# A change to a kernel

A Trainium2 kernel in raw Bass. Each change is traced through the code before it is run; then its result is given, and at the end why.

## The inputs

From the reference program:

~~~python
kernel_name = 'mk_vit_tower_d2_tok_img256_r4_b7e58d'
~~~

The reference program's inputs, by name, type and shape:

~~~text
x: float32 [8, 3, 128, 128]
L0_tok_Wp: float32 [768, 64]
L0_tok_bp: float32 [64]
L0_tok_W1: float32 [2, 64]
L0_tok_b1: float32 [64]
L0_tok_W2: float32 [64, 64]
L0_tok_b2: float32 [64]
L0_attn_gamma: float32 [64]
L0_attn_beta: float32 [64]
L0_attn_Wq: float32 [64, 256]
L0_attn_Wk: float32 [64, 256]
L0_attn_Wv: float32 [64, 256]
L0_attn_Wg: float32 [64, 256]
L0_attn_bg: float32 [256]
L0_attn_Wo: float32 [256, 64]
L0_attn_bo: float32 [64]
L0_ffn_Wr: float32 [64, 64]
L0_ffn_br: float32 [64]
L0_ffn_W1: float32 [64, 64, 128]
L0_ffn_b1: float32 [64, 128]
L0_ffn_W2: float32 [64, 128, 64]
L0_ffn_b2: float32 [64, 64]
L1_attn_W1: float32 [64, 64]
L1_attn_W2: float32 [64, 64]
L1_attn_bias: float32 [64]
L1_attn_memory_weights: float32 [41, 64]
L1_ffn_route_id: int32 [64]
L1_ffn_Wi: float32 [128, 64]
L1_ffn_bi: float32 [128]
L1_ffn_Wr: float32 [2, 16, 128, 128]
L1_ffn_br: float32 [2, 16, 128]
L1_ffn_Ws: float32 [2, 1, 128, 128]
L1_ffn_bs: float32 [2, 1, 128]
L1_ffn_Wo: float32 [64, 128]
L1_ffn_bo: float32 [64]
~~~

## The kernel

This version passes the check below. Parts that the changes do not touch are left out, as marked.

~~~python
from contextlib import ExitStack
import concourse.bass as bass
from concourse import mybir
F32 = mybir.dt.float32
F32R = mybir.dt.float32r
BF16 = mybir.dt.bfloat16
I32 = mybir.dt.int32
U32 = mybir.dt.uint32
ALU = mybir.AluOpType
ACT = mybir.ActivationFunctionType
AX = mybir.AxisListType
P = 128
B, CH, IMG, PATCH = 8, 3, 128, 16
NP = IMG // PATCH
T = NP * NP
N = B * T
J = N // P
TJ = T // J
D = 64
HEADS, HC = 8, 32
E, HID = 64, 128
TAPS = 40
PAIRS = TAPS // 2 + 1
NL, NE = 2, 16
EPS = 1e-5
SCALE = 1.0 / (HC ** 0.5) / (T ** 0.5)
POS = dict(grid=(3, N), pos_w1=(3, D))
EARLY = dict(ident=(P, P), fold=(P, D), pos_w2=(D + 2, D), gamma=(P, 1), beta=(P, 1),
             bg=(P, HEADS), expert_no=(P, E), off_head=(D, D), part_no=(P, 1), bo_row=(P, D))
LATE = dict(route=(P, T), wr=(D + 1, E), b1_t=(HID, E), b2e=(E, D), w2c=(P, D), mw_t=(P, PAIRS + 1), w1c=(D, D),
            bias_row=(P, D), wi_t=(D, HID), bi=(HID, 1), bs=(HID, NL), ws=(HID, NL * HID), br=(NE, NL * HID),
            wo2_t=(HID, D), bo2_row=(P, D))
KB = CH * PATCH * PATCH // P
PAIR_BANKS = (3, 5, 6, 4, 1, 7)
RING = len(PAIR_BANKS)
SUM_PAIR = E // 2 - RING
SUM_BANK = PAIR_BANKS[SUM_PAIR % RING]
PE_PAIRS = 11
HALVES = (slice(0, N // 2), slice(N // 2, N))
X2_BANKS, X3_BANKS, X4_BANKS = (4, 6), (1, 4), (5, 6)
O_BANKS = (7, 6, 1, 4)
WI_BANKS = (1, 4)
FFN_BANKS = (7, 0)
GATE_STEP = 4
TURN_STEP = 3
PEELED = 2
WARM = dict(start=9, embedding=3, norm_0=9, turned_0=4, softmax=1, att_turned=3, gating=1, norm_1=6,
            turned_1=4, norm_2=10, turned_2=2, filter=1, norm_3=2, turned_3=1, layer=4)
def build_tower(nc, I, out):
    with ExitStack() as ctx:
        def sb(name, shape, dt=F32):
            return ctx.enter_context(nc.sbuf_tensor(name, shape, dt))
        def sem(name):
            return ctx.enter_context(nc.semaphore(name))
        bank = [ctx.enter_context(nc.psum_tensor(f"bank{i}", [P, 512], F32)) for i in range(8)]
        gates_dram = nc.dram_tensor("gates_dram", (E, N), F32, kind="Internal")
# ... lines 57 to 59 left out
        def part(tile, table, name):
            at = 0
            for n, (rows, cols) in table.items():
                if n == name:
                    return tile[0:rows, at:at + cols]
                at += cols
        ident = part(early, EARLY, "ident")
# ... lines 67 to 78 left out
        wr = part(late, LATE, "wr")
        b1_t = part(late, LATE, "b1_t")
        b2e = part(late, LATE, "b2e")
# ... lines 82 to 92 left out
        wide = sb("wide", [P, 8 * N])
# ... lines 94 to 100 left out
        h1 = sb("h1", [P, J, D])
# ... lines 102 to 129 left out
        o4 = gexp
        wo_diag = sb("wo_diag", [P, HEADS, J * D])
        x2_one = sb("x2_one", [D + 1, N])
        x_ab = sb("x_ab", [P, 2, N], F32R)
        w1_raw = sb("w1_raw", [P, E // 2, HID])
        w1_hl = sb("w1_hl", [P, E, HID], F32R)
        w2e = sb("w2e", [HID, E, D])
        top8 = sb("top8", [P, J, 8])
        top_i = sb("top_i", [P, J, 8], U32)
# ... lines 139 to 144 left out
        comb = sb("comb", [P, J, E])
        gates_sb = room[:, 0:RING * N].rearrange("p (i n) -> p i n", i=RING)
        c_t = room[0:D, 9 * N:10 * N]
        hb = wide[:, 0:4 * N].rearrange("p (u n) -> p u n", u=4)
        prod = wide[:, 4 * N:6 * N].rearrange("p (i n) -> p i n", i=2)
        half = sb("half", [P, N])
        mw_rel = sb("mw_rel", [P, PAIRS])
# ... lines 152 to 156 left out
        route_f = sb("route_f", [P, NP, B])
        route_x = sb("route_x", [P, N])
        mask_t = sb("mask_t", [NE, N])
        wr_t = w1_raw
        ws_t = sb("ws_t", [HID, NL, HID])
        x4_t = room[0:D, 8 * N:9 * N]
        hf = wide[:, 4 * N:7 * N].rearrange("p (l n) -> p l n", l=NL + 1)
        hm = wide[:, 0:4 * N].rearrange("p (u n) -> p u n", u=4)
        dma = {n: sem("dma_" + n) for n in ("pos", "early", "late", "wp", "qkvg", "wo", "w2e", "wr_t", "gates_out", "out")}
        dma_x = [sem(f"dma_x{k}") for k in range(KB // 2)]
        dma_gates = [sem(f"dma_gates{u}") for u in range(RING)]
        dma_w1 = [sem(f"dma_w1_{k}") for k in range(8)]
        zeroed = sem("zeroed")
        pool_step = sem("pool_step")
        dve_step = sem("dve_step")
# ... lines 172 to 194 left out
        h1_made = sem("h1_made")
        x2_turned = sem("x2_turned")
        x2_kept = sem("x2_kept")
        x_split = sem("x_split")
        x_high = sem("x_high")
        ws_kept = sem("ws_kept")
        wr_summed = sem("wr_summed")
        logit_made = sem("logit_made")
# ... lines 203 to 205 left out
        comb_ready = sem("comb_ready")
        c_turned = sem("c_turned")
        c_kept = sem("c_kept")
        w1_split = sem("w1_split")
        h_made = sem("h_made")
        h_relu = sem("h_relu")
        out_made = sem("out_made")
        prod_ready = sem("prod_ready")
        acc_ready = sem("acc_ready")
        logits_read = sem("logits_read")
# ... lines 216 to 238 left out
        def _(sp):
            sp.dma_start(wp[:, :, :], I["wp"]).then_inc(dma["wp"], 16)
            for k in range(KB // 2):
                sp.dma_start(patches[:, 2 * k:2 * k + 2, :], I["patches"][:, 2 * k:2 * k + 2, :]).then_inc(dma_x[k], 16)
            sp.dma_start(early[:, :], I["early"]).then_inc(dma["early"], 16)
            sp.dma_start(w_qkvg[:, :, :, :], I["qkvg"]).then_inc(dma["qkvg"], 16)
            def load_w1(k):
                if k >= 4:
                    sp.wait_ge(w1_split, k - 3)
                for r in range(2):
                    sp.dma_start(w1_raw[r * D:(r + 1) * D, (k % 4) * 8:(k % 4 + 1) * 8, :],
                                 I["w1"][:, 8 * k:8 * k + 8, :]).then_inc(dma_w1[k], 16)
            for k in range(4):
                load_w1(k)
            sp.dma_start(wo_diag[:, :, :], I["wo_diag"]).then_inc(dma["wo"], 16)
            sp.dma_start(late[:, :], I["late"]).then_inc(dma["late"], 16)
            sp.dma_start(w2e[:, :, :], I["w2e"]).then_inc(dma["w2e"], 16)
            for k in range(4, 8):
                load_w1(k)
            def spread(i, u, used):
                if used is not None:
                    sp.wait_ge(prod_ready, used)
                for r in range(2):
                    sp.dma_start(gates_sb[r * D:(r + 1) * D, u, :],
                                 gates_dram.ap()[bass.ds(i * 2 + r, 1), :].to_broadcast([D, N])).then_inc(dma_gates[u], 16)
            sp.wait_ge(c_kept, 1)
            sp.dma_start(gates_dram.ap(), c_t[:, :]).then_inc(dma["gates_out"], 16)
            sp.wait_ge(dma["gates_out"], 16)
            for i in range(RING):
                spread(i, i, None)
            sp.wait_ge(w1_split, 8)
            sp.dma_start(wr_t[:, :, :], I["wr_t"]).then_inc(dma["wr_t"], 16)
            with sp.Fori(1, E // 2 // RING) as g:
                for u in range(RING):
                    spread(g * RING + u, u, g * RING + (u - RING + 1))
            for i in range(E // 2 // RING * RING, E // 2):
                spread(i, i % RING, i - RING + 1)
            sp.wait_ge(h4_ready, 1)
            sp.dma_start(out, h4[:, :, :]).then_inc(dma["out"], 16)
            sp.wait_ge(dma["out"], 16)
        @block.gpsimd
        def _(pool):
            steps = [0]
            def kept(ins):
                steps[0] += 1
                ins.then_inc(pool_step, 1)
                pool.wait_ge(pool_step, steps[0])
            filled = [0]
            def fill(tile, value):
                filled[0] += 1
                nc.gpsimd.memset(tile, value).then_inc(zeroed, 1)
                pool.wait_ge(zeroed, filled[0])
            fill(zeros[:, :], 0.0)
            fill(pos_hid[D:D + 2, :], 1.0)
            fill(eps[:, 0:1], EPS)
            fill(eps[:, 1:2], EPS * EPS)
            fill(x2_one[D:D + 1, :], 1.0)
            fill(xp[D:P, 0:B], 0.0)
            def split_w1(k):
                es = slice(k * E // 8, (k + 1) * E // 8)
                raw = slice((k % 4) * 8, (k % 4 + 1) * 8)
                pool.wait_ge(dma_w1[k], 32)
                kept(nc.gpsimd.tensor_scalar(w1_hl[:, es, :], w1_raw[:, raw, :], 1.0, 0.0, ALU.mult, ALU.add))
                nc.gpsimd.tensor_tensor(w1_hl[D:P, es, :], w1_raw[D:P, raw, :], w1_hl[D:P, es, :].bitcast(F32),
                                        ALU.subtract).then_inc(w1_split, 1)
                pool.wait_ge(w1_split, k + 1)
            pool.wait_ge(dma["late"], 16)
            kept(nc.gpsimd.tensor_tensor(mw_rel[:, :], mw_t[:, 0:PAIRS], mw_t[:, PAIRS:PAIRS + 1].to_broadcast([P, PAIRS]), ALU.subtract))
            kept(nc.gpsimd.tensor_tensor(wc[:, :, :], mw_rel[:, 0:PE_PAIRS].unsqueeze(2).to_broadcast([P, PE_PAIRS, D]),
                                         w2c.unsqueeze(1).to_broadcast([P, PE_PAIRS, D]), ALU.mult))
            kept(nc.gpsimd.tensor_copy(wc[0:D, 0, :], w1c))
            nc.gpsimd.tensor_tensor(w_total[:, :], mw_t[0:D, PAIRS:PAIRS + 1].to_broadcast([D, D]), w2c[0:D],
                                    ALU.mult).then_inc(wc_ready, 1)
            pool.wait_ge(wc_ready, 1)
            for k in range(8):
                split_w1(k)
            pool.wait_ge(dma["wr_t"], 16)
            pool.wait_ge(ws_kept, 1)
            for q in range(NL * NE // 4):
                ns = slice(4 * q, 4 * q + 4)
                nc.gpsimd.tensor_tensor(wr_t[:, ns, :], wr_t[:, ns, :], ws_t[:, q // (NE // 4), :].unsqueeze(1).to_broadcast([HID, 4, HID]),
                                        ALU.add).then_inc(wr_summed, 1)
                pool.wait_ge(wr_summed, q + 1)
        @block.scalar
        def _(act):
            A = nc.scalar.activation
            def root(n, scale, which):
                act.wait_ge(var_ready, J * (n + 1))
                A(std[:, :], mean_var[:, :, 1], ACT.Sqrt, bias=eps[:, which:which + 1], scale=scale).then_inc(std_ready, 1)
            def load_table(func, k):
                A(table_turn[:, k:k + 1], eps[:, 0:1], func).then_inc(table_step, 1)
            act.dma_start(pos_table[:, :], I["pos"]).then_inc(dma["pos"], 16)
            act.wait_ge(zeroed, 6)
            load_table(ACT.Sqrt, 0)
            act.wait_ge(pos_made, 1)
            A(pos_hid[0:D, :], bank[3][0:D, :], ACT.Relu).then_inc(pos_relu, 1)
            act.wait_ge(emb_made, 1)
            for cols in HALVES:
                A(emb_half[:, cols], bank[0][:, cols], ACT.Copy).then_inc(emb_kept, 1)
            root(0, 1.0 + EPS, 1)
            load_table(ACT.Exp, 1)
            act.wait_ge(x1_turned, 1)
            A(mn_t[:, :, :].rearrange("p q n -> p (q n)"), bank[4][:, 0:2 * P], ACT.Identity, bias=beta, scale=gamma).then_inc(mn_a, 1)
            act.wait_ge(x_norm, 1)
            for h in range(HEADS):
                act.wait_ge(proj_made, 1 + h // 4)
                A(gexp[:, h, :, :].rearrange("p l b -> p (l b)"), bank[6 + h // 4][:, (h % 4) * P:(h % 4 + 1) * P], ACT.Exp,
                  bias=neg_bg[:, h:h + 1], scale=-1.0).then_inc(proj_act, 1)
            for m, dst in enumerate((q4, k4, v4)):
                for r in range(2):
                    act.wait_ge(proj_made, 3 + 2 * m + r)
                    A(dst[:, :, 4 * r:4 * r + 4, :].rearrange("p l h b -> p h l b"),
                      bank[2 * m + r][:, :].rearrange("p (h l b) -> p h l b", h=4, b=B), ACT.Copy).then_inc(proj_act, 1)
            act.wait_ge(sm_bias_ready, 1)
            A(sm_exp[:, :], sm[:, :], ACT.Exp, bias=sm_bias[:, 0:1], scale=SCALE, accum_out=sm_sum[:, 0:1]).then_inc(sm_exp_ready, 1)
            for k in (0, 2):
                act.wait_ge(vt_made, k + 1)
                A(vt[:, 4 * k:4 * k + 4, :].rearrange("p l c -> p (l c)"), bank[1 + k][0:D, :], ACT.Copy).then_inc(vt_act, 1)
            act.wait_ge(table_step, 1)
            load_table(ACT.Sqrt, 0)
            root(1, 1.0, 0)
            act.wait_ge(table_step, 2)
            load_table(ACT.Exp, 1)
            act.wait_ge(x_norm, 2)
            A(h1[:, :, :].rearrange("p j d -> p (j d)"), bank[3][:, 0:J * D], ACT.Copy).then_inc(h1_kept, 1)
            for k, cols in enumerate(HALVES):
                act.wait_ge(x2_turned, k + 1)
                A(x_ab[:, 0, cols], bank[X2_BANKS[k]][:, HALVES[0]], ACT.Copy).then_inc(x_high, 1)
            for k, cols in enumerate(HALVES):
                act.wait_ge(x_split, k + 1)
                A(x2_one[0:D, cols], bank[X2_BANKS[k]][0:D, HALVES[0]], ACT.Copy).then_inc(x2_kept, 1)
            act.wait_ge(dma["late"], 16)
            def relu(e, u, pairs_out):
                act.wait_ge(h_made, e + 1)
                if pairs_out is not None:
                    act.wait_ge(out_made, pairs_out)
                A(hb[:, u, :], bank[(0, 2)[u % 2]][:, :], ACT.Relu, bias=b1_t[:, bass.ds(e, 1)]).then_inc(h_relu, 1)
            for e in range(4 * PEELED):
                if e == GATE_STEP:
                    act.wait_ge(gap_ready, 1)
                    A(gap_exp[:, :], gap[:, :], ACT.Exp).then_inc(gap_exp_ready, 1)
                if e == 2 * TURN_STEP + 1:
                    act.wait_ge(c_turned, 1)
                    A(c_t[:, :], bank[1][0:D, :], ACT.Copy).then_inc(c_kept, 1)
                relu(e, e % 4, e // 2 - 1 if e >= 4 else None)
            with act.Fori(PEELED, E // 4) as g:
                for u in range(4):
                    relu(g * 4 + u, u, g * 2 + (u // 2 - 1))
            act.wait_ge(table_step, 3)
            load_table(ACT.Sqrt, 0)
            root(2, 1.0, 0)
            for k, cols in enumerate(HALVES):
                act.wait_ge(x3_turned, k + 1)
                A(xp[0:D, cols], bank[X3_BANKS[k]][0:D, HALVES[0]], ACT.Copy).then_inc(xp_top, 1)
            act.wait_ge(conv_made, 1)
            for cols in HALVES:
                A(half[:, cols], bank[2][:, cols], ACT.Copy).then_inc(conv_kept, 1)
            root(3, 1.0, 0)
            for k, cols in enumerate(HALVES):
                act.wait_ge(x4_turned, k + 1)
                A(x4_t[:, cols], bank[X4_BANKS[k]][0:D, HALVES[0]], ACT.Copy).then_inc(x4_kept, 1)
            for k, cols in enumerate(HALVES):
                act.wait_ge(ffn_made, k + 1)
                A(hf[:, 0, cols], bank[WI_BANKS[k]][:, cols], ACT.Relu, bias=bi[:, 0:1]).then_inc(ffn_relu, 1)
            for l in range(NL):
                act.wait_ge(hm_used, (l + 1) * NE)
                for cols in HALVES:
                    A(hf[:, l + 1, cols], bank[FFN_BANKS[l]][:, cols], ACT.Relu, bias=bs[:, l:l + 1]).then_inc(ffn_relu, 1)
        @block.vector
        def _(dve):
            V = nc.vector
            steps = [0]
            def count(ins):
                steps[0] += 1
                ins.then_inc(dve_step, 1)
            def settle():
                dve.wait_ge(dve_step, steps[0])
            def kept(ins):
                count(ins)
                settle()
            def res(b):
                return bank[b][:, 0:J * D].rearrange("p (j d) -> p j d", j=J)
            def keep(n, b, bias, dst):
                V.tensor_tensor(dst[:, :, :], res(b), bias.unsqueeze(1).to_broadcast([P, J, D]), ALU.add).then_inc(h_kept, 1)
            def layer_norm(n, src, dst):
                for j in range(J):
                    count(V.bn_stats(stats[:, j, :], src[:, j, :]))
                settle()
                for j in range(J):
                    V.bn_aggr(mean_var[:, j, :], stats[:, j, :]).then_inc(var_ready, 1)
                dve.wait_ge(var_ready, J * (n + 1))
                kept(V.tensor_tensor(centred[:, :, :], src, mean_var[:, :, 0:1].to_broadcast([P, J, D]), ALU.subtract))
                dve.wait_ge(std_ready, n + 1)
                kept(V.reciprocal(rstd[:, :], std[:, :]))
                V.tensor_tensor(dst, centred[:, :, :], rstd[:, :].unsqueeze(2).to_broadcast([P, J, D]), ALU.mult).then_inc(x_norm, 1)
            dve.wait_ge(dma["early"], 16)
            kept(V.tensor_scalar(neg_bg[:, :], bg, -1.0, None, ALU.mult))
            dve.wait_ge(tok_made, 1)
# ... lines 437 to 443 left out
            kept(V.tensor_reduce(sm_max[:, :], sm[:, :], AX.X, ALU.max))
            V.tensor_scalar(sm_bias[:, :], sm_max[:, :], -SCALE, None, ALU.mult).then_inc(sm_bias_ready, 1)
            dve.wait_ge(sm_exp_ready, 1)
            kept(V.reciprocal(sm_rec[:, :], sm_sum[:, :]))
            V.tensor_scalar(att[:, :], sm_exp[:, :], sm_rec[:, 0:1], None, ALU.mult).then_inc(att_ready, 1)
            dve.wait_ge(vt_made, 2)
            V.tensor_copy(vt[:, 4:8, :].rearrange("p l c -> p (l c)"), bank[2][0:D, :]).then_inc(vt_dve, 1)
# ... lines 451 to 454 left out
            for k in range(4):
                dve.wait_ge(o_made, k + 1)
                ls = slice(4 * k, 4 * k + 4)
                V.tensor_tensor(o4[:, :, ls, :], bank[O_BANKS[k]][:, 0:4 * D].rearrange("p (l h b) -> p h l b", h=HEADS, b=B),
                                g4[:, :, ls, :], ALU.mult).then_inc(o_gated, 1)
            dve.wait_ge(h1_made, 1)
            dve.wait_ge(x1_turned, 1)
            layer_norm(1, res(3), xn[:, :, :])
            for k, cols in enumerate(HALVES):
                dve.wait_ge(x_high, k + 1)
                V.tensor_tensor(x_ab[:, 1, cols], bank[X2_BANKS[k]][:, HALVES[0]], x_ab[:, 0, cols].bitcast(F32), ALU.subtract).then_inc(x_split, 1)
            dve.wait_ge(logit_made, 1)
            for j in range(J):
                count(V.max(top8[:, j, :], bank[7][:, j * E:(j + 1) * E]))
            settle()
            V.tensor_tensor(gap[:, :], top8[:, :, 1], top8[:, :, 0], ALU.subtract).then_inc(gap_ready, 1)
            for j in range(J):
                V.max_index(top_i[:, j, :], top8[:, j, :], bank[7][:, j * E:(j + 1) * E]).then_inc(logits_read, 1)
            dve.wait_ge(logits_read, J)
            kept(V.tensor_copy(top_f[:, :, :].rearrange("p k j -> p j k"), top_i[:, :, 0:2]))
            kept(V.tensor_tensor(chosen[:, :, :, :], top_f[:, :, :].unsqueeze(3).to_broadcast([P, 2, J, E]),
# ... lines 476 to 479 left out
            kept(V.tensor_tensor(gate[:, 1, :], gate[:, 0, :], gap_exp[:, :], ALU.mult))
            kept(V.tensor_tensor(chosen[:, :, :, :], chosen[:, :, :, :], gate[:, :, :].unsqueeze(3).to_broadcast([P, 2, J, E]), ALU.mult))
            V.tensor_tensor(comb[:, :, :], chosen[:, 0, :, :], chosen[:, 1, :, :], ALU.add).then_inc(comb_ready, 1)
            dve.wait_ge(dma["late"], 16)
            kept(V.tensor_copy(route_f[:, :, :], route.rearrange("p (b y) -> p y b", b=B)))
            kept(V.tensor_copy(route_x[:, :].rearrange("p (y x b) -> p y x b", y=NP, b=B),
                               route_f[:, :, :].unsqueeze(2).to_broadcast([P, NP, NP, B])))
            V.tensor_scalar(mask_t[:, :], route_x[0:NE, :], part_no, None, ALU.is_equal).then_inc(mask_ready, 1)
            V.tensor_tensor(ws_t[:, :, :], ws.rearrange("p (l o) -> p l o", l=NL), ident.unsqueeze(1).to_broadcast([P, NL, P]),
                            ALU.add).then_inc(ws_kept, 1)
            def gated(i, u, times, k):
                dve.wait_ge(out_made, i + 1)
                dve.wait_ge(dma_gates[u], times * 32)
                V.tensor_tensor(prod[:, k, :], bank[PAIR_BANKS[u]][:, :], gates_sb[:, u, :], ALU.mult).then_inc(prod_ready, 1)
            def summed(i, k):
                dve.wait_ge(prod_ready, i + 1)
                dve.wait_ge(acc_ready, i)
                V.tensor_tensor(half[:, :], half[:, :], prod[:, k, :], ALU.add).then_inc(acc_ready, 1)
            gated(0, 0, 1, 0)
            dve.wait_ge(prod_ready, 1)
            V.tensor_copy(half[:, :], prod[:, 0, :]).then_inc(acc_ready, 1)
            for i in range(1, RING):
                gated(i, i, 1, i % 2)
                summed(i, i % 2)
            with dve.Fori(1, E // 2 // RING) as g:
                for u in range(RING):
                    gated(g * RING + u, u, g + 1, u % 2)
                    summed(g * RING + u, u % 2)
            for i in range(E // 2 // RING * RING, E // 2 - 1):
                gated(i, i % RING, i // RING + 1, i % 2)
                summed(i, i % 2)
            i, u = E // 2 - 1, (E // 2 - 1) % RING
            dve.wait_ge(out_made, i + 1)
            dve.wait_ge(dma_gates[u], (i // RING + 1) * 32)
            for cols in HALVES:
                V.tensor_tensor(prod[:, 1, cols], bank[PAIR_BANKS[u]][:, cols], gates_sb[:, u, cols], ALU.mult).then_inc(prod_ready, 1)
            dve.wait_ge(t3_made, 1)
            layer_norm(2, res(SUM_BANK), xn[:, :, :])
            keep(2, SUM_BANK, bias_row, h2b)
            for k in range(2):
                dve.wait_ge(x3_turned, k + 1)
                V.tensor_copy(xp[D:P, B + k * N // 2:B + (k + 1) * N // 2], bank[X3_BANKS[k]][D:P, HALVES[0]]).then_inc(xp_low, 1)
            dve.wait_ge(xp_top, 2)
            V.tensor_reduce(total[:, :], xp[0:D, 0:N].rearrange("p (t b) -> p b t", b=B), AX.X, ALU.add).then_inc(total_ready, 1)
            dve.wait_ge(wc_ready, 1)
            dve.wait_ge(xp_low, 2)
            for i in range(PE_PAIRS, PAIRS):
                rows, lag, r = P if i < PAIRS - 1 else D, 2 * i * B, i % 2
                sums = x_taps[0:rows, r, lag:N]
                if i < PE_PAIRS + 2:
                    V.tensor_scalar(sums, xp[0:rows, 0:N - lag], mw_rel[0:rows, i:i + 1], None, ALU.mult).then_inc(taps_ready, 1)
                else:
                    dve.wait_ge(taps_ready, i - PE_PAIRS - 1)
                    V.scalar_tensor_tensor(sums, xp[0:rows, 0:N - lag], mw_rel[0:rows, i:i + 1], sums, ALU.mult,
                                           ALU.add).then_inc(taps_ready, 1)
            dve.wait_ge(t4_made, 1)
            layer_norm(3, res(3), xn[:, :, :])
            keep(3, 3, bo2_row, h3b)
            def masked(n, l, e, cols):
                V.scalar_tensor_tensor(hm[:, n % 4, cols], route_x[:, cols], float(e), hf[:, l, cols], ALU.is_equal,
                                       ALU.mult).then_inc(hm_ready, 1)
            for l in range(NL):
                for e in range(NE):
# ... lines 543 to 554 left out
        def _(pe):
            mm = nc.tensor.matmul
            def keep_warm(n, b=5):
                for _ in range(n):
                    mm(bank[b][:, :], zeros[:, 0:P], zeros[:, :], start=True, stop=True)
            def turn(banks, made, copies):
                for j in range(J):
                    for r in range(copies):
                        last = mm(bank[banks[j // 2]][r * D:(r + 1) * D, j % 2 * P:(j % 2 + 1) * P], xn[:, j, :], ident, start=True, stop=True)
                    if j % 2 == 1:
                        last.then_inc(made, 1)
# ... lines 566 to 617 left out
            pe.wait_ge(att_ready, 1)
            nc.tensor.transpose(bank[0][0:D, D:2 * D], att[:, :], ident[0:D, 0:D]).then_inc(att_turned, 1)
            keep_warm(WARM["att_turned"])
            pe.wait_ge(att_t_ready, 1)
            for l in range(TJ):
# ... lines 623 to 625 left out
                if l % 4 == 3:
                    last.then_inc(o_made, 1)
            def open_with(dst, kept_h):
                mm(bank[dst][:, 0:J * D], ident, kept_h[:, :, :].rearrange("p j d -> p (j d)"), start=True, stop=False)
            open_with(3, h0b)
            pe.wait_ge(dma["wo"], 16)
            keep_warm(WARM["gating"])
            pe.wait_ge(o_gated, 4)
# ... lines 634 to 639 left out
            turn(X2_BANKS, x2_turned, 2)
            pe.wait_ge(dma["late"], 16)
            keep_warm(WARM["turned_1"])
            pe.wait_ge(h1_kept, 1)
            pe.wait_ge(x_high, 2)
            def first_layer(e):
                if e % 8 == 0:
                    pe.wait_ge(w1_split, e // 8 + 1)
                if e >= 2:
                    pe.wait_ge(h_relu, e - 1)
                mm(bank[(0, 2)[e % 2]][:, :], w1_hl[:, e, :], x_ab[:, 0, :], start=True, stop=False)
                if e == 0:
                    pe.wait_ge(x_split, 2)
                mm(bank[(0, 2)[e % 2]][:, :], w1_hl[:, e, :], x_ab[:, 1, :], start=False, stop=True).then_inc(h_made, 1)
            def second_layer(i):
                pe.wait_ge(h_relu, 2 * i + 2)
                if i >= RING:
                    pe.wait_ge(prod_ready, i - RING + 1)
                for k in range(2):
                    e = 2 * i + k
                    last = mm(bank[PAIR_BANKS[i % RING]][k * D:(k + 1) * D, :], w2e[:, e, :], hb[:, e % 4, :], start=True, stop=True)
                last.then_inc(out_made, 1)
            pe.wait_ge(dma["w2e"], 16)
            for i in range(E // 2):
                first_layer(2 * i)
                if i == TURN_STEP:
                    pe.wait_ge(comb_ready, 1)
                    for j in range(J):
                        last = nc.tensor.transpose(bank[1][0:D, j * P:(j + 1) * P], comb[:, j, :], ident)
                    last.then_inc(c_turned, 1)
                first_layer(2 * i + 1)
                if i == 0:
                    pe.wait_ge(x2_kept, 2)
                    for j in range(J):
                        last = mm(bank[7][:, j * E:(j + 1) * E], x2_one[:, j * P:(j + 1) * P], wr, start=True, stop=True)
                    last.then_inc(logit_made, 1)
                if i == TURN_STEP + 1:
                    pe.wait_ge(c_kept, 1)
                    pe.wait_ge(logits_read, J)
                if i >= 1:
                    second_layer(i - 1)
                if i == E // 2 - 1:
                    pe.wait_ge(prod_ready, SUM_PAIR + 1)
                    open_with(SUM_BANK, h1)
                    for j in range(J):
                        mm(bank[SUM_BANK][:, j * D:(j + 1) * D], c_t[:, j * P:(j + 1) * P], b2e, start=False, stop=False)
            second_layer(E // 2 - 1)
            def fold_rows(dst, src, last_part, made=None, halves=None, before=0):
                for j in range(J):
                    if halves is not None and j % 2 == 0:
                        pe.wait_ge(halves, before + j // 2 + 1)
                    last = mm(bank[dst][:, j * D:(j + 1) * D], src[:, j * P:(j + 1) * P], fold, start=False, stop=last_part and j == J - 1)
                if last_part:
                    last.then_inc(made, 1)
            pe.wait_ge(acc_ready, E // 2 - 1)
            fold_rows(SUM_BANK, half, False)
            fold_rows(SUM_BANK, prod[:, 1, :], True, t3_made, prod_ready, E // 2 - 1)
# ... lines 697 to 746 left out
def table(names, rows, height=P):
    import numpy as np
    wide = np.zeros((height, sum(c for _, c in names.values())), np.float32)
    at = 0
    for name, (r, c) in names.items():
        wide[0:r, at:at + c] = rows[name]
        at += c
    return wide
def laid_out(x, w):
    import numpy as np
    def twice(a):
        return np.concatenate([a, a])
    def every_row(a, r=P):
        return np.broadcast_to(a.reshape(1, -1), (r, a.size))
    head = np.arange(D) // B
    t = np.arange(N) // B
    last = np.float32(NP - 1)
# ... lines 764 to 801 left out
    return dict(
        pos=table(POS, c, 3), early=table(EARLY, c), late=table(LATE, c),
        patches=patches.transpose(1, 0, 2), wp=w["L0_tok_Wp"].reshape(KB, P, D).transpose(1, 0, 2),
        qkvg=qkvg.reshape(P, 4, HEADS, D), wo_diag=wo.reshape(P, HEADS, J * D),
        w1=w["L0_ffn_W1"].transpose(1, 0, 2), w2e=w["L0_ffn_W2"].transpose(1, 0, 2),
        wr_t=w["L1_ffn_Wr"].transpose(3, 0, 1, 2).reshape(HID, NL * NE, HID))
def kernel(**inputs):
    import numpy as _np
    import concourse.bacc as _bacc
    from concourse import mybir as _mybir
    from concourse.bass_utils import run_bass_kernel_spmd as _run
    nc = _bacc.Bacc("TRN2", target_bir_lowering=False, num_devices=1)
    arrays, aps = {}, {}
    inputs = {name: _np.asarray(a) for name, a in inputs.items()}
    for name, a in laid_out(inputs.pop("x"), inputs).items():
        a = _np.ascontiguousarray(a)
        arrays[f"in_{name}"] = a
        aps[name] = nc.dram_tensor(f"in_{name}", a.shape, _mybir.dt.from_np(a.dtype), kind="ExternalInput").ap()
    out = nc.dram_tensor("out", (P, J, D), F32, kind="ExternalOutput").ap()
    build_tower(nc, aps, out)
    r = _run(nc, [arrays], core_ids=[0])
    return r.results[0]["out"].reshape(TJ, B, J, D).transpose(1, 2, 0, 3).reshape(B, T, D)
~~~

## The check

Each version is built for the chip and then run in the instruction-level simulator with its race detector on. The run must end, and the outputs must be finite and agree with the reference within bounds. A version can fail by a data race, a semaphore race, a deadlock, NaN or inf, wrong values, a read of memory that it has not written, or a refusal by the build. The simulator fills memory that was never written with NaN and refuses most reads of bytes that still belong to an earlier tile. The race detector takes semaphore waits and drains, with what follows from them, as order. Queue order serves between TensorE's matmuls and transposes, except in the row-tile case below; on another engine it does not order a compute instruction's write after an earlier compute instruction's read, whatever the distance. It also counts as data races, when nothing orders them, two engines on one PSUM bank and 32-partition quadrant, reads included; two matmuls from different row tiles of one tiling mode into one bank and quadrant; and two Pool instructions in which different Q7 cores both read or both write the same 16 partitions, the cores being counted from each operand's start partition. A wait on an engine's compute instruction covers its earlier compute instructions. Most reads of SBUF or PSUM bytes last written under another tensor's name are refused, padding included.

## Change 1, to the kernel above

~~~diff
--- before.py
+++ after.py
@@ -31,19 +31,21 @@
             bias_row=(P, D), wi_t=(D, HID), bi=(HID, 1), bs=(HID, NL), ws=(HID, NL * HID), br=(NE, NL * HID),
             wo2_t=(HID, D), bo2_row=(P, D))
 KB = CH * PATCH * PATCH // P
-PAIR_BANKS = (3, 5, 6, 4, 1, 7)
-RING = len(PAIR_BANKS)
-SUM_PAIR = E // 2 - RING
-SUM_BANK = PAIR_BANKS[SUM_PAIR % RING]
+Z_BANKS = (0, 2, 5, 7)
+Y_BANKS = (3, 6, 4, 1)
+QUAD = len(Z_BANKS)
+RING = 6
+LEAD = 4
+HELD = QUAD * LEAD
+SUM_BANK = Z_BANKS[0]
+TURN_PAIR = 3
 PE_PAIRS = 11
 HALVES = (slice(0, N // 2), slice(N // 2, N))
 X2_BANKS, X3_BANKS, X4_BANKS = (4, 6), (1, 4), (5, 6)
 O_BANKS = (7, 6, 1, 4)
 WI_BANKS = (1, 4)
 FFN_BANKS = (7, 0)
-GATE_STEP = 4
-TURN_STEP = 3
-PEELED = 2
+GATE_STEP = 6
 WARM = dict(start=9, embedding=3, norm_0=9, turned_0=4, softmax=1, att_turned=3, gating=1, norm_1=6,
             turned_1=4, norm_2=10, turned_2=2, filter=1, norm_3=2, turned_3=1, layer=4)
 def build_tower(nc, I, out):
@@ -130,9 +132,9 @@
         o4 = gexp
         wo_diag = sb("wo_diag", [P, HEADS, J * D])
         x2_one = sb("x2_one", [D + 1, N])
-        x_ab = sb("x_ab", [P, 2, N], F32R)
-        w1_raw = sb("w1_raw", [P, E // 2, HID])
-        w1_hl = sb("w1_hl", [P, E, HID], F32R)
+        x2_two = sb("x2_two", [P, N])
+        w1_two = sb("w1_two", [P, E // 2, HID])
+        hb = sb("hb", [HID, HELD, N])
         w2e = sb("w2e", [HID, E, D])
         top8 = sb("top8", [P, J, 8])
         top_i = sb("top_i", [P, J, 8], U32)
@@ -145,7 +147,6 @@
         comb = sb("comb", [P, J, E])
         gates_sb = room[:, 0:RING * N].rearrange("p (i n) -> p i n", i=RING)
         c_t = room[0:D, 9 * N:10 * N]
-        hb = wide[:, 0:4 * N].rearrange("p (u n) -> p u n", u=4)
         prod = wide[:, 4 * N:6 * N].rearrange("p (i n) -> p i n", i=2)
         half = sb("half", [P, N])
         mw_rel = sb("mw_rel", [P, PAIRS])
@@ -157,7 +158,7 @@
         route_f = sb("route_f", [P, NP, B])
         route_x = sb("route_x", [P, N])
         mask_t = sb("mask_t", [NE, N])
-        wr_t = w1_raw
+        wr_t = sb("wr_t", [HID, NL * NE, HID])
         ws_t = sb("ws_t", [HID, NL, HID])
         x4_t = room[0:D, 8 * N:9 * N]
         hf = wide[:, 4 * N:7 * N].rearrange("p (l n) -> p l n", l=NL + 1)
@@ -165,7 +166,7 @@
         dma = {n: sem("dma_" + n) for n in ("pos", "early", "late", "wp", "qkvg", "wo", "w2e", "wr_t", "gates_out", "out")}
         dma_x = [sem(f"dma_x{k}") for k in range(KB // 2)]
         dma_gates = [sem(f"dma_gates{u}") for u in range(RING)]
-        dma_w1 = [sem(f"dma_w1_{k}") for k in range(8)]
+        dma_w1 = [sem(f"dma_w1_{k}") for k in range(4)]
         zeroed = sem("zeroed")
         pool_step = sem("pool_step")
         dve_step = sem("dve_step")
@@ -195,8 +196,7 @@
         h1_made = sem("h1_made")
         x2_turned = sem("x2_turned")
         x2_kept = sem("x2_kept")
-        x_split = sem("x_split")
-        x_high = sem("x_high")
+        x2_copied = sem("x2_copied")
         ws_kept = sem("ws_kept")
         wr_summed = sem("wr_summed")
         logit_made = sem("logit_made")
@@ -206,7 +206,6 @@
         comb_ready = sem("comb_ready")
         c_turned = sem("c_turned")
         c_kept = sem("c_kept")
-        w1_split = sem("w1_split")
         h_made = sem("h_made")
         h_relu = sem("h_relu")
         out_made = sem("out_made")
@@ -242,37 +241,23 @@
                 sp.dma_start(patches[:, 2 * k:2 * k + 2, :], I["patches"][:, 2 * k:2 * k + 2, :]).then_inc(dma_x[k], 16)
             sp.dma_start(early[:, :], I["early"]).then_inc(dma["early"], 16)
             sp.dma_start(w_qkvg[:, :, :, :], I["qkvg"]).then_inc(dma["qkvg"], 16)
-            def load_w1(k):
-                if k >= 4:
-                    sp.wait_ge(w1_split, k - 3)
-                for r in range(2):
-                    sp.dma_start(w1_raw[r * D:(r + 1) * D, (k % 4) * 8:(k % 4 + 1) * 8, :],
-                                 I["w1"][:, 8 * k:8 * k + 8, :]).then_inc(dma_w1[k], 16)
             for k in range(4):
-                load_w1(k)
+                es = slice(8 * k, 8 * k + 8)
+                sp.dma_start(w1_two[:, es, :], I["w1"][:, es, :]).then_inc(dma_w1[k], 16)
             sp.dma_start(wo_diag[:, :, :], I["wo_diag"]).then_inc(dma["wo"], 16)
             sp.dma_start(late[:, :], I["late"]).then_inc(dma["late"], 16)
             sp.dma_start(w2e[:, :, :], I["w2e"]).then_inc(dma["w2e"], 16)
-            for k in range(4, 8):
-                load_w1(k)
-            def spread(i, u, used):
-                if used is not None:
-                    sp.wait_ge(prod_ready, used)
-                for r in range(2):
-                    sp.dma_start(gates_sb[r * D:(r + 1) * D, u, :],
-                                 gates_dram.ap()[bass.ds(i * 2 + r, 1), :].to_broadcast([D, N])).then_inc(dma_gates[u], 16)
+            sp.dma_start(wr_t[:, :, :], I["wr_t"]).then_inc(dma["wr_t"], 16)
             sp.wait_ge(c_kept, 1)
             sp.dma_start(gates_dram.ap(), c_t[:, :]).then_inc(dma["gates_out"], 16)
             sp.wait_ge(dma["gates_out"], 16)
-            for i in range(RING):
-                spread(i, i, None)
-            sp.wait_ge(w1_split, 8)
-            sp.dma_start(wr_t[:, :, :], I["wr_t"]).then_inc(dma["wr_t"], 16)
-            with sp.Fori(1, E // 2 // RING) as g:
-                for u in range(RING):
-                    spread(g * RING + u, u, g * RING + (u - RING + 1))
-            for i in range(E // 2 // RING * RING, E // 2):
-                spread(i, i % RING, i - RING + 1)
+            for i in range(E // 2):
+                u = i % RING
+                if i >= RING:
+                    sp.wait_ge(prod_ready, i - RING + 1)
+                for r in range(2):
+                    sp.dma_start(gates_sb[r * D:(r + 1) * D, u, :],
+                                 gates_dram.ap()[2 * i + r:2 * i + r + 1, :].to_broadcast([D, N])).then_inc(dma_gates[u], 16)
             sp.wait_ge(h4_ready, 1)
             sp.dma_start(out, h4[:, :, :]).then_inc(dma["out"], 16)
             sp.wait_ge(dma["out"], 16)
@@ -294,14 +279,6 @@
             fill(eps[:, 1:2], EPS * EPS)
             fill(x2_one[D:D + 1, :], 1.0)
             fill(xp[D:P, 0:B], 0.0)
-            def split_w1(k):
-                es = slice(k * E // 8, (k + 1) * E // 8)
-                raw = slice((k % 4) * 8, (k % 4 + 1) * 8)
-                pool.wait_ge(dma_w1[k], 32)
-                kept(nc.gpsimd.tensor_scalar(w1_hl[:, es, :], w1_raw[:, raw, :], 1.0, 0.0, ALU.mult, ALU.add))
-                nc.gpsimd.tensor_tensor(w1_hl[D:P, es, :], w1_raw[D:P, raw, :], w1_hl[D:P, es, :].bitcast(F32),
-                                        ALU.subtract).then_inc(w1_split, 1)
-                pool.wait_ge(w1_split, k + 1)
             pool.wait_ge(dma["late"], 16)
             kept(nc.gpsimd.tensor_tensor(mw_rel[:, :], mw_t[:, 0:PAIRS], mw_t[:, PAIRS:PAIRS + 1].to_broadcast([P, PAIRS]), ALU.subtract))
             kept(nc.gpsimd.tensor_tensor(wc[:, :, :], mw_rel[:, 0:PE_PAIRS].unsqueeze(2).to_broadcast([P, PE_PAIRS, D]),
@@ -310,8 +287,6 @@
             nc.gpsimd.tensor_tensor(w_total[:, :], mw_t[0:D, PAIRS:PAIRS + 1].to_broadcast([D, D]), w2c[0:D],
                                     ALU.mult).then_inc(wc_ready, 1)
             pool.wait_ge(wc_ready, 1)
-            for k in range(8):
-                split_w1(k)
             pool.wait_ge(dma["wr_t"], 16)
             pool.wait_ge(ws_kept, 1)
             for q in range(NL * NE // 4):
@@ -363,27 +338,16 @@
             A(h1[:, :, :].rearrange("p j d -> p (j d)"), bank[3][:, 0:J * D], ACT.Copy).then_inc(h1_kept, 1)
             for k, cols in enumerate(HALVES):
                 act.wait_ge(x2_turned, k + 1)
-                A(x_ab[:, 0, cols], bank[X2_BANKS[k]][:, HALVES[0]], ACT.Copy).then_inc(x_high, 1)
-            for k, cols in enumerate(HALVES):
-                act.wait_ge(x_split, k + 1)
-                A(x2_one[0:D, cols], bank[X2_BANKS[k]][0:D, HALVES[0]], ACT.Copy).then_inc(x2_kept, 1)
+                A(x2_two[:, cols], bank[X2_BANKS[k]][:, HALVES[0]], ACT.Copy).then_inc(x2_copied, 1)
             act.wait_ge(dma["late"], 16)
-            def relu(e, u, pairs_out):
-                act.wait_ge(h_made, e + 1)
-                if pairs_out is not None:
-                    act.wait_ge(out_made, pairs_out)
-                A(hb[:, u, :], bank[(0, 2)[u % 2]][:, :], ACT.Relu, bias=b1_t[:, bass.ds(e, 1)]).then_inc(h_relu, 1)
-            for e in range(4 * PEELED):
+            for e in range(E):
                 if e == GATE_STEP:
                     act.wait_ge(gap_ready, 1)
                     A(gap_exp[:, :], gap[:, :], ACT.Exp).then_inc(gap_exp_ready, 1)
-                if e == 2 * TURN_STEP + 1:
-                    act.wait_ge(c_turned, 1)
-                    A(c_t[:, :], bank[1][0:D, :], ACT.Copy).then_inc(c_kept, 1)
-                relu(e, e % 4, e // 2 - 1 if e >= 4 else None)
-            with act.Fori(PEELED, E // 4) as g:
-                for u in range(4):
-                    relu(g * 4 + u, u, g * 2 + (u // 2 - 1))
+                act.wait_ge(h_made, e // 2 + 1)
+                if e >= HELD:
+                    act.wait_ge(out_made, (e - HELD) // 2 + 1)
+                A(hb[:, e % HELD, :], bank[Z_BANKS[e % QUAD]][:, :], ACT.Relu, bias=b1_t[:, e:e + 1]).then_inc(h_relu, 1)
             act.wait_ge(table_step, 3)
             load_table(ACT.Sqrt, 0)
             root(2, 1.0, 0)
@@ -461,15 +425,15 @@
             dve.wait_ge(x1_turned, 1)
             layer_norm(1, res(3), xn[:, :, :])
             for k, cols in enumerate(HALVES):
-                dve.wait_ge(x_high, k + 1)
-                V.tensor_tensor(x_ab[:, 1, cols], bank[X2_BANKS[k]][:, HALVES[0]], x_ab[:, 0, cols].bitcast(F32), ALU.subtract).then_inc(x_split, 1)
+                dve.wait_ge(x2_copied, k + 1)
+                V.tensor_copy(x2_one[0:D, cols], x2_two[0:D, cols]).then_inc(x2_kept, 1)
             dve.wait_ge(logit_made, 1)
             for j in range(J):
-                count(V.max(top8[:, j, :], bank[7][:, j * E:(j + 1) * E]))
+                count(V.max(top8[:, j, :], bank[Y_BANKS[TURN_PAIR]][:, j * E:(j + 1) * E]))
             settle()
             V.tensor_tensor(gap[:, :], top8[:, :, 1], top8[:, :, 0], ALU.subtract).then_inc(gap_ready, 1)
             for j in range(J):
-                V.max_index(top_i[:, j, :], top8[:, j, :], bank[7][:, j * E:(j + 1) * E]).then_inc(logits_read, 1)
+                V.max_index(top_i[:, j, :], top8[:, j, :], bank[Y_BANKS[TURN_PAIR]][:, j * E:(j + 1) * E]).then_inc(logits_read, 1)
             dve.wait_ge(logits_read, J)
             kept(V.tensor_copy(top_f[:, :, :].rearrange("p k j -> p j k"), top_i[:, :, 0:2]))
             kept(V.tensor_tensor(chosen[:, :, :, :], top_f[:, :, :].unsqueeze(3).to_broadcast([P, 2, J, E]),
@@ -480,6 +444,8 @@
             kept(V.tensor_tensor(gate[:, 1, :], gate[:, 0, :], gap_exp[:, :], ALU.mult))
             kept(V.tensor_tensor(chosen[:, :, :, :], chosen[:, :, :, :], gate[:, :, :].unsqueeze(3).to_broadcast([P, 2, J, E]), ALU.mult))
             V.tensor_tensor(comb[:, :, :], chosen[:, 0, :, :], chosen[:, 1, :, :], ALU.add).then_inc(comb_ready, 1)
+            dve.wait_ge(c_turned, 1)
+            V.tensor_copy(c_t[:, :], bank[Y_BANKS[TURN_PAIR]][0:D, :]).then_inc(c_kept, 1)
             dve.wait_ge(dma["late"], 16)
             kept(V.tensor_copy(route_f[:, :, :], route.rearrange("p (b y) -> p y b", b=B)))
             kept(V.tensor_copy(route_x[:, :].rearrange("p (y x b) -> p y x b", y=NP, b=B),
@@ -487,32 +453,24 @@
             V.tensor_scalar(mask_t[:, :], route_x[0:NE, :], part_no, None, ALU.is_equal).then_inc(mask_ready, 1)
             V.tensor_tensor(ws_t[:, :, :], ws.rearrange("p (l o) -> p l o", l=NL), ident.unsqueeze(1).to_broadcast([P, NL, P]),
                             ALU.add).then_inc(ws_kept, 1)
-            def gated(i, u, times, k):
+            for i in range(E // 2 - 1):
+                u = i % RING
                 dve.wait_ge(out_made, i + 1)
-                dve.wait_ge(dma_gates[u], times * 32)
-                V.tensor_tensor(prod[:, k, :], bank[PAIR_BANKS[u]][:, :], gates_sb[:, u, :], ALU.mult).then_inc(prod_ready, 1)
-            def summed(i, k):
+                dve.wait_ge(dma_gates[u], (i // RING + 1) * 32)
+                if i >= 2:
+                    dve.wait_ge(acc_ready, i - 1)
+                V.tensor_tensor(prod[:, i % 2, :], bank[Y_BANKS[i % QUAD]][:, :], gates_sb[:, u, :], ALU.mult).then_inc(prod_ready, 1)
                 dve.wait_ge(prod_ready, i + 1)
-                dve.wait_ge(acc_ready, i)
-                V.tensor_tensor(half[:, :], half[:, :], prod[:, k, :], ALU.add).then_inc(acc_ready, 1)
-            gated(0, 0, 1, 0)
-            dve.wait_ge(prod_ready, 1)
-            V.tensor_copy(half[:, :], prod[:, 0, :]).then_inc(acc_ready, 1)
-            for i in range(1, RING):
-                gated(i, i, 1, i % 2)
-                summed(i, i % 2)
-            with dve.Fori(1, E // 2 // RING) as g:
-                for u in range(RING):
-                    gated(g * RING + u, u, g + 1, u % 2)
-                    summed(g * RING + u, u % 2)
-            for i in range(E // 2 // RING * RING, E // 2 - 1):
-                gated(i, i % RING, i // RING + 1, i % 2)
-                summed(i, i % 2)
+                if i == 0:
+                    V.tensor_copy(half[:, :], prod[:, 0, :]).then_inc(acc_ready, 1)
+                else:
+                    dve.wait_ge(acc_ready, i)
+                    V.tensor_tensor(half[:, :], half[:, :], prod[:, i % 2, :], ALU.add).then_inc(acc_ready, 1)
             i, u = E // 2 - 1, (E // 2 - 1) % RING
             dve.wait_ge(out_made, i + 1)
             dve.wait_ge(dma_gates[u], (i // RING + 1) * 32)
             for cols in HALVES:
-                V.tensor_tensor(prod[:, 1, cols], bank[PAIR_BANKS[u]][:, cols], gates_sb[:, u, cols], ALU.mult).then_inc(prod_ready, 1)
+                V.tensor_tensor(prod[:, 1, cols], bank[Y_BANKS[i % QUAD]][:, cols], gates_sb[:, u, cols], ALU.mult).then_inc(prod_ready, 1)
             dve.wait_ge(t3_made, 1)
             layer_norm(2, res(SUM_BANK), xn[:, :, :])
             keep(2, SUM_BANK, bias_row, h2b)
@@ -641,49 +599,47 @@
             pe.wait_ge(dma["late"], 16)
             keep_warm(WARM["turned_1"])
             pe.wait_ge(h1_kept, 1)
-            pe.wait_ge(x_high, 2)
-            def first_layer(e):
-                if e % 8 == 0:
-                    pe.wait_ge(w1_split, e // 8 + 1)
-                if e >= 2:
-                    pe.wait_ge(h_relu, e - 1)
-                mm(bank[(0, 2)[e % 2]][:, :], w1_hl[:, e, :], x_ab[:, 0, :], start=True, stop=False)
-                if e == 0:
-                    pe.wait_ge(x_split, 2)
-                mm(bank[(0, 2)[e % 2]][:, :], w1_hl[:, e, :], x_ab[:, 1, :], start=False, stop=True).then_inc(h_made, 1)
+            pe.wait_ge(x2_copied, 2)
+            def first_layer(q):
+                for i in (2 * q, 2 * q + 1):
+                    if i % 8 == 0:
+                        pe.wait_ge(dma_w1[i // 8], 16)
+                    if q >= 1:
+                        pe.wait_ge(h_relu, 2 * i - QUAD + 2)
+                    for r in range(2):
+                        rows = slice(r * D, (r + 1) * D)
+                        last = mm(bank[Z_BANKS[(2 * i + r) % QUAD]][:, :], w1_two[rows, i, :], x2_two[rows, :], start=True, stop=True)
+                    last.then_inc(h_made, 1)
             def second_layer(i):
                 pe.wait_ge(h_relu, 2 * i + 2)
-                if i >= RING:
-                    pe.wait_ge(prod_ready, i - RING + 1)
+                if i >= QUAD:
+                    pe.wait_ge(prod_ready, i - QUAD + 1)
                 for k in range(2):
                     e = 2 * i + k
-                    last = mm(bank[PAIR_BANKS[i % RING]][k * D:(k + 1) * D, :], w2e[:, e, :], hb[:, e % 4, :], start=True, stop=True)
+                    last = mm(bank[Y_BANKS[i % QUAD]][k * D:(k + 1) * D, :], w2e[:, e, :], hb[:, e % HELD, :], start=True, stop=True)
                 last.then_inc(out_made, 1)
+            first_layer(0)
+            pe.wait_ge(x2_kept, 2)
+            for j in range(J):
+                last = mm(bank[Y_BANKS[TURN_PAIR]][:, j * E:(j + 1) * E], x2_one[:, j * P:(j + 1) * P], wr, start=True, stop=True)
+            last.then_inc(logit_made, 1)
+            for q in range(1, LEAD):
+                first_layer(q)
             pe.wait_ge(dma["w2e"], 16)
             for i in range(E // 2):
-                first_layer(2 * i)
-                if i == TURN_STEP:
+                if i == TURN_PAIR:
                     pe.wait_ge(comb_ready, 1)
                     for j in range(J):
-                        last = nc.tensor.transpose(bank[1][0:D, j * P:(j + 1) * P], comb[:, j, :], ident)
+                        last = nc.tensor.transpose(bank[Y_BANKS[TURN_PAIR]][0:D, j * P:(j + 1) * P], comb[:, j, :], ident)
                     last.then_inc(c_turned, 1)
-                first_layer(2 * i + 1)
-                if i == 0:
-                    pe.wait_ge(x2_kept, 2)
-                    for j in range(J):
-                        last = mm(bank[7][:, j * E:(j + 1) * E], x2_one[:, j * P:(j + 1) * P], wr, start=True, stop=True)
-                    last.then_inc(logit_made, 1)
-                if i == TURN_STEP + 1:
                     pe.wait_ge(c_kept, 1)
-                    pe.wait_ge(logits_read, J)
-                if i >= 1:
-                    second_layer(i - 1)
-                if i == E // 2 - 1:
-                    pe.wait_ge(prod_ready, SUM_PAIR + 1)
-                    open_with(SUM_BANK, h1)
-                    for j in range(J):
-                        mm(bank[SUM_BANK][:, j * D:(j + 1) * D], c_t[:, j * P:(j + 1) * P], b2e, start=False, stop=False)
-            second_layer(E // 2 - 1)
+                second_layer(i)
+                if i % 2 == 1 and i // 2 + LEAD < E // QUAD:
+                    first_layer(i // 2 + LEAD)
+            pe.wait_ge(h_relu, E - QUAD + 1)
+            open_with(SUM_BANK, h1)
+            for j in range(J):
+                mm(bank[SUM_BANK][:, j * D:(j + 1) * D], c_t[:, j * P:(j + 1) * P], b2e, start=False, stop=False)
             def fold_rows(dst, src, last_part, made=None, halves=None, before=0):
                 for j in range(J):
                     if halves is not None and j % 2 == 0:
@@ -803,7 +759,7 @@
         pos=table(POS, c, 3), early=table(EARLY, c), late=table(LATE, c),
         patches=patches.transpose(1, 0, 2), wp=w["L0_tok_Wp"].reshape(KB, P, D).transpose(1, 0, 2),
         qkvg=qkvg.reshape(P, 4, HEADS, D), wo_diag=wo.reshape(P, HEADS, J * D),
-        w1=w["L0_ffn_W1"].transpose(1, 0, 2), w2e=w["L0_ffn_W2"].transpose(1, 0, 2),
+        w1=w["L0_ffn_W1"].reshape(E // 2, 2, D, HID).transpose(1, 2, 0, 3).reshape(P, E // 2, HID), w2e=w["L0_ffn_W2"].transpose(1, 0, 2),
         wr_t=w["L1_ffn_Wr"].transpose(3, 0, 1, 2).reshape(HID, NL * NE, HID))
 def kernel(**inputs):
     import numpy as _np
~~~

### Trace

1. The hunks, in order.
 - Constants: `Z_BANKS` (0,2,5,7), `Y_BANKS` (3,6,4,1), `QUAD` 4, `RING` 6, `HELD` 16, `SUM_BANK` 6 → 0, `GATE_STEP` 6.
 - Buffers: `x_ab`, `w1_raw`, `w1_hl` go; `x2_two`, `w1_two`, own `hb` and own `wr_t` come.
 - Semaphores: `x_split`, `x_high`, `w1_split` go; `x2_copied` comes; `dma_w1` has 4.
 - SP: four w1 loads, early `wr_t` load, unrolled gate spreads.
 - Pool: `split_w1` goes.
 - ACT: one copy to `x2_two`; unrolled relu; no `c_t` copy.
 - DVE: `x2_one` copy, logits in bank 1, `c_t` copy, unrolled gating.
 - PE: row-tiled fp32 `first_layer`, `second_layer` on Y banks, new issue order, sum opened at the end.
 - Host: w1 repacked.

2. Host layout. `reshape(E // 2, 2, D, HID).transpose(1, 2, 0, 3).reshape(P, E // 2, HID)` puts expert 2i+r at partitions 64r to 64r+63, column block i. `w1_two[rows, i, :]` reads exactly that. `turn(X2_BANKS, x2_turned, 2)` writes the turned rows twice, so `x2_two[rows, :]` holds the same x in both halves. Both operands start at partition 0 or 64, and both are F32. Other parts of `laid_out` are left out. The layout agrees.

3. Do two row tiles meet in one bank? Bank index is `(2 * i + r) % QUAD`. Even i: r=0 goes to bank 0, r=1 to bank 2. Odd i: r=0 to bank 5, r=1 to bank 7. Row tile 0 therefore always uses 0 and 5, row tile 64 always 2 and 7. Within `first_layer` no bank sees both.

4. Only the r=1 matmul increments `h_made`, while ACT also reads the r=0 bank. Is that sound? The Trainium skill (TensorE page) says that matmuls complete in program order even when tiles overlap, so one increment on the last is enough. ACT waits `h_made >= e // 2 + 1`: 1 for e=0,1; 32 for e=63. PE gives 32 increments. Correct.

5. Z bank reuse. i=2: `h_relu >= 2 * i - QUAD + 2` = 2, so e=0,1 were read. i=3: 4. i=9: 16, covering e=14,15 in banks 5 and 7. i=31: 60, covering e=58,59. Each covers the last readers.

6. First use of the Z banks. Bank 5 holds `keep_warm` output, which is full-height, followed by row tile 0. The same pair of heights meets in the sum bank, where `open_with` (K=128) is followed by `c_t` (K=64). These are not two row tiles of one tiling mode, and program-order completion holds. Bank 7 was an O bank read by DVE; `pe.wait_ge(o_gated, 4)` covers it. Banks 0 and 2 served attention; the later waits on `att_t_ready`, `o_gated` and `x2_copied` cover the DVE and ACT reads. Parts of that section are left out.

7. x2 path. ACT copies banks 4 and 6 into `x2_two`, and PE waits `x2_copied` 2. DVE waits k+1 and copies to `x2_one[0:D]`; PE waits `x2_kept` 2 before the logits. Row 64 is filled by Pool before `zeroed` 6, which ACT waited on long before. All 65 rows are written under their own name. Both new copies are legal: ACT reads PSUM, and DVE reads and writes SBUF.

8. Bank 1. Logits are written after `first_layer(0)`; its older O contents are covered by `o_gated`. DVE reads by `max` and `max_index`, then `logits_read` 4 precedes `comb_ready`. PE waits `comb_ready` at i=3 and transposes into bank 1; DVE waits `c_turned`, copies, and increments `c_kept`; PE waits it before `second_layer(3)`. The removed wait on `logits_read` is replaced by the chain through `comb_ready`.

9. Other Y banks. i=0 uses bank 3, whose readers are ACT's `h1` copy (`h1_kept`) and DVE's layer norm, ahead of the turn. i=1 and 2 use banks 6 and 4, covered by `x2_copied` 2. i=4 waits `prod_ready` 1 and i=31 waits 28, each the read of pair i−4. ACT reads only 0,2,5,7 while DVE reads only 3,6,4,1, so their banks are disjoint.

10. Could the start deadlock? PE issues pairs 0 to 7 of the first layer; i=7 needs `h_relu` 12. ACT at e=6 waits `gap_ready`, which needs the logits, already issued after `first_layer(0)` without a relu wait. `first_layer(4)` comes after `second_layer(1)` and needs `h_relu` 14 then 16; `h_made` 8 is available and e=0..15 need no `out_made`. ACT e=16 waits `out_made` 1, already issued. At i=3 `comb_ready` needs `gap_exp`, from e=6. Middle: after i=15, `first_layer(11)` needs `h_relu` 42 and 44; e=43 needs `out_made` 14, met. Last: `second_layer(31)` needs 64, and e=63 needs `out_made` 24. It progresses.

11. `hb` slots: e=16 overwrites slot 0 after `out_made` 1, e=63 slot 15 after 24, which is pair 23 (experts 46,47). Correct.

12. Gates. Slot i%6 is reloaded after `prod_ready >= i - 5`, the multiply of pair i−6. DVE waits 32 per round, and the second round's DMAs are issued only after that wait was met. i=31: slot 1, 192 = 6 rounds, and pairs 1,7,13,19,25,31 are six. No mixed count arises. `c_t` at 9N to 10N lies clear of 0 to 6N.

13. DVE products. i=2 waits `acc_ready` 1, the read of `prod[:, 0]`. Each sum waits `prod_ready` i+1 and `acc_ready` i. Final halves overwrite `prod[:, 1]`, last read by sum 29; `acc_ready` 30 was waited at i=30. Totals: `acc_ready` 31, `prod_ready` 33; PE's fold waits 31, then 32 and 33. Correct.

14. Sum in bank 0. `open_with` follows `second_layer(31)`, which waited `h_relu` 64, and so every ACT read of bank 0. `c_t` was waited through `c_kept`, `b2e` through `late`. One start, the rest accumulate; no other group opens there. Later printed users are FFN layer 1 (bank 0), long after `keep(2, ...)`. PE's later section is left out.

15. Waits lost with `w1_split`. They also carried Pool's `wc` and `w_total` to PE. DVE waits `wc_ready` itself; PE's filter section and any `wc_ready` wait there are left out. `wr_t` now has its own buffer beside its load, `dma["wr_t"]` and `ws_kept`, so its reuse hazard has vanished.

16. Space per partition: out 16+32+4 = 52 KiB; in 2+16+32+16 = 66 KiB. Growth is 14 KiB on about 208 usable. Many allocations are left out, so the total cannot be formed. The large printed ones (`wide`, `room`, `hb`, `w1_two`, `w2e`, `wr_t`, `wo_diag`) come to roughly 124 KiB; this stays an open risk without a shown fault.

17. Weighing. No printed line gives a failure. The riskiest new access is ACT's read of the r=0 bank on an increment attached to the other row tile; in-order completion together with `act.wait_ge(h_made, e // 2 + 1)` closes it. Remaining doubt lies in unseen space and in PE's unseen waits for `wc`. The forecast is a pass.

Verdict before the run: it passes the check (chance of passing: 77 in 100).

### Result

The version passed the check.

## Why change 1 passed

A near version deadlocked:

~~~text
DeadlockException: Deadlock detected!
simulate(): machine quiescent with 43 timeline(s) still parked — deadlock:
  core 0 I-1182: parked on SemWait { wait: SyncWait { sync_type: semaphore, id: 163, ant_name: Some("h_relu"), wait_mode: sem_ge_imm, wait_value: Some(14), wait_reg: None }, receive_overhead_ns: 29 }
  core 0 I-1559: parked on SemWait { wait: SyncWait { sync_type: semaphore, id: 96, ant_name: Some("barrier_Pool_Activation_PE_DVE_SP_gather"), wait_mode: sem_ge_imm, wait_value: Some(4), wait_reg: None }, receive_overhead_ns: 8 }
[cut]
~~~

From that version to this one:

~~~diff
--- before.py
+++ after.py
@@ -47,5 +47,4 @@
 FFN_BANKS = (7, 0)
 GATE_STEP = 6
-KEEP_STEP = 13
 WARM = dict(start=9, embedding=3, norm_0=9, turned_0=4, softmax=1, att_turned=3, gating=1, norm_1=6,
             turned_1=4, norm_2=10, turned_2=2, filter=1, norm_3=2, turned_3=1, layer=4)
@@ -346,7 +345,4 @@
                     act.wait_ge(gap_ready, 1)
                     A(gap_exp[:, :], gap[:, :], ACT.Exp).then_inc(gap_exp_ready, 1)
-                if e == KEEP_STEP:
-                    act.wait_ge(c_turned, 1)
-                    A(c_t[:, :], bank[Y_BANKS[TURN_PAIR]][0:D, :], ACT.Copy).then_inc(c_kept, 1)
                 act.wait_ge(h_made, e // 2 + 1)
                 if e >= HELD:
@@ -449,4 +445,6 @@
             kept(V.tensor_tensor(chosen[:, :, :, :], chosen[:, :, :, :], gate[:, :, :].unsqueeze(3).to_broadcast([P, 2, J, E]), ALU.mult))
             V.tensor_tensor(comb[:, :, :], chosen[:, 0, :, :], chosen[:, 1, :, :], ALU.add).then_inc(comb_ready, 1)
+            dve.wait_ge(c_turned, 1)
+            V.tensor_copy(c_t[:, :], bank[Y_BANKS[TURN_PAIR]][0:D, :]).then_inc(c_kept, 1)
             dve.wait_ge(dma["late"], 16)
             kept(V.tensor_copy(route_f[:, :, :], route.rearrange("p (b y) -> p y b", b=B)))
~~~

The easiest place to break is the loop between relu, first layer and turn. PE issues pairs 0 to 7, then `second_layer(0)` and `second_layer(1)`, then `first_layer(4)`. There pair 8 waits `h_relu` at 2·8 − 4 + 2 = 14 and pair 9 waits 16. The transposes that raise `c_turned` come only later, at i = 3.

In the near version ACT stopped at `if e == KEEP_STEP:` (13) on `act.wait_ge(c_turned, 1)`, after relus e = 0 to 12. `h_relu` stood at 13 and PE needed 14, which is the parked wait printed, `wait_value: Some(14)`. The message does not name the partner; the code gives `c_turned`.

Here `dve.wait_ge(c_turned, 1)` stands in DVE's stream after `comb_ready`. Beside `h_made`, which pairs 0 to 7 supply, ACT waits only for `gap_ready` at e = 6, whose logits are already issued, so relus 0 to 15 run and `h_relu` reaches 16. PE then passes both waits, reaches the turn, and `c_kept` follows. `second_layer(0)` to `second_layer(2)` need no `prod_ready`, so DVE's stop there blocks nothing.

The rule is from the code: an engine's later instructions cannot run past its own unmet wait.

On a chip. No chip run of this version is shown, and a pass in the simulator leaves that open.

The trace in hindsight. Step 10 decided it: it follows `gap_ready`, `h_relu` 14 and 16, and `comb_ready`; step 8 adds `c_turned` and `c_kept`.

Step 9 is false as worded: "ACT reads only 0,2,5,7 while DVE reads only 3,6,4,1". That holds for the relu and gating loop. Elsewhere ACT reads banks 3, 4 and 6 (`h1`, `x2_two`), as the same step says of bank 3, and DVE reads bank 0 in `layer_norm(2, res(SUM_BANK), ...)`.

Steps 6, 14, 15 and 16 leaned partly on left-out lines; in step 16 the size of `room` is not printed, so its 124 KiB assumes the 10N columns seen. The pass settles, for the build and simulator, the space doubt and the unseen waits for `wc`.

To carry over. When a copy that waits on a later PE step sits among increments PE needs to reach that step, count the increments issued before the wait against the value PE waits for (13 against 14 here), and check which engine's queue holds the wait.
